# A change to a kernel

A Trainium2 kernel in raw Bass. Each change is traced through the code before it is run; then its result is given, and at the end why.

## The inputs

The reference program's inputs, by name, type and shape:

~~~text
L0_attn_hidden_states: float32 [8, 512, 128]
L0_attn_Wq: float32 [128, 128]
L0_attn_Wk: float32 [128, 128]
L0_attn_Wv: float32 [128, 128]
L0_attn_Wlr: float32 [32, 128]
L0_attn_Wg: float32 [128, 128]
L0_attn_Wo: float32 [128, 128]
L0_attn_cq: float32 [128, 4]
L0_attn_ck: float32 [128, 4]
L0_attn_cv: float32 [128, 4]
L0_attn_W_in_init: float32 [1, 4, 16, 8]
L0_attn_W_out_init: float32 [1, 4, 16, 8]
L0_attn_ln_g: float32 [8]
L0_attn_ln_b: float32 [8]
L0_ffn_W_router: float32 [8, 128]
L0_ffn_W_gate: float32 [8, 512, 128]
L0_ffn_W_up: float32 [8, 512, 128]
L0_ffn_W_down: float32 [8, 128, 512]
L1_attn_in_proj_w: float32 [128, 512]
L1_attn_conv_w: float32 [256, 1, 4]
L1_attn_conv_b: float32 [256]
L1_attn_x_proj_w: float32 [256, 96]
L1_attn_dt_proj_w: float32 [64, 256]
L1_attn_dt_proj_b: float32 [256]
L1_attn_A_log: float32 [256, 16]
L1_attn_D_param: float32 [256]
L1_attn_out_proj_w: float32 [256, 128]
L1_ffn_gate_w: float32 [128, 8]
L1_ffn_gate_b: float32 [8]
L1_ffn_w1: float32 [8, 128, 512]
L1_ffn_b1: float32 [8, 512]
L1_ffn_w2: float32 [8, 512, 128]
L1_ffn_b2: float32 [8, 128]
~~~

## The kernel

This version passes the check below. Parts that the changes do not touch are left out, as marked.

~~~python
from contextlib import ExitStack
import concourse.bass as bass
from concourse import mybir
F32 = mybir.dt.float32
BF16 = mybir.dt.bfloat16
I32 = mybir.dt.int32
U32 = mybir.dt.uint32
ALU = mybir.AluOpType
ACT = mybir.ActivationFunctionType
AX_X = mybir.AxisListType.X
P = 128
B, L, D = 8, 512, 128
T = B * L
NT = T // P
G4 = NT // 4
H, HD, DI, CH = 16, 8, 4, 16
NCH = L // CH
E = 8
F = 512
FC = F // P
CONV = 4
TILES_A = 2 * T // P + E
CAP = int(1.25 * T / E)
CT = CAP // P
DIN, NS, DTR = 256, 16, 64
XD = DTR + 2 * NS
GD = DIN // P
TPS = 3
ROUTED_STEPS = TILES_A // TPS
FIRST = 3
AFTER = FIRST + ROUTED_STEPS
SPLIT = 3 * P
PARTS = ((0, SPLIT), (SPLIT, L))
EPS = 1e-5
SKIP = 1 << 20
def bc(ap, axis, n):
    a = ap.unsqueeze(axis)
    shape = list(a.shape)
    shape[axis] = n
    return a.broadcast_to(shape)
def flat(a):
    return a if len(a.shape) == 2 else a.rearrange("p a b -> p (a b)") if len(a.shape) == 3 else a.rearrange("p a b c -> p (a b c)")
class Region:
    def __init__(self, tile):
        self.cols, self.at = flat(tile), 0
    def take(self, *shape):
        n = 1
        for s in shape:
            n *= s
        a = self.cols[:, self.at:self.at + n]
        self.at += n
        assert self.at <= self.cols.shape[1]
        if len(shape) == 2:
            a = a.rearrange("p (a b) -> p a b", a=shape[0])
        if len(shape) == 3:
            a = a.rearrange("p (a b c) -> p a b c", a=shape[0], b=shape[1])
        return a
class Order:
    def __init__(self, eng, sem):
        self.eng, self.sem, self.base, self.n = eng, sem, 0, 0
    def mark(self, ins):
        self.n += 1
        ins.then_inc(self.sem, 1)
        return self.n
    def wait(self, n=None):
        n = self.n if n is None else n
        v = self.base + n
        self.eng.wait_ge(self.sem, v)
    def link(self, ins):
        self.mark(ins)
        self.wait()
    def loop(self, c, first, per):
        self.base, self.n = c * per + first, 0
    def end(self, first, per, trips):
        assert self.n == per, (self.n, per)
        self.base, self.n = first + per * trips, 0
    def total(self):
        return self.base + self.n
def build(nc, d):
    with ExitStack() as ctx:
        def sb(name, shape, dt=F32):
            return ctx.enter_context(nc.sbuf_tensor(name, shape, dt))
        def sem(name):
            return ctx.enter_context(nc.semaphore(name))
        def dram(name, shape):
            return nc.dram_tensor(name, shape, F32).ap()
        qkv_scr = dram("qkv_scr", [3, P, T])
        lr_scr = dram("lr_scr", [2 * H, T])
        o_scr = [dram(f"o_scr{n}", [B * H, HD * (hi - lo)]) for n, (lo, hi) in enumerate(PARTS)]
        slots_x = dram("slots_x", [TILES_A * P, D])
        slots_y = dram("slots_y", [TILES_A * P, D])
        slots_x1 = dram("slots_x1", [E * CAP, D])
        slots_y1 = dram("slots_y1", [E * CAP, D])
        bc_scr = dram("bc_scr", [2 * 2 * NS, L])
        ps = ctx.enter_context(nc.psum_tensor("ps", [P, 8, 512], F32))
        ident = sb("ident", [P, P])
        upper = sb("upper", [P, P])
        ones = sb("ones", [P, P])
        iota_e = sb("iota_e", [P, E])
        iota_t = sb("iota_t", [P, TILES_A])
        first_of_e = sb("first_of_e", [P, E, NT])
        x = sb("x", [P, NT, D])
        xn = sb("xn", [P, NT, D])
        xnT = sb("xnT", [P, T])
        stats = sb("stats", [P, NT, 6])
        mv = sb("mv", [P, NT, 2])
        rstd = sb("rstd", [P, NT])
        wproj = sb("wproj", [P, 4 * P])
        wlr = sb("wlr", [P, 2 * H])
        wo = sb("wo", [P, D])
        taps = sb("taps", [P, 3, CONV])
        ln_gb = sb("ln_gb", [P, 2])
        wrt = sb("wrt", [P, E])
        wg_a = sb("wg_a", [P, E * F])
        wu_a = sb("wu_a", [P, E * F])
        wd_a = sb("wd_a", [P, E * FC * D])
        cv = sb("cv", [P, 4, L])
        gateT = sb("gateT", [P, T])
        K = sb("K", [P, HD, L])
        V = sb("V", [P, HD, L])
        Q = sb("Q", [P, HD, L])
        O = sb("O", [P, HD, L])
        nrm = sb("nrm", [P, 2, L])
        LR = sb("LR", [P, 2, L])
# ... lines 125 to 139 left out
            def __init__(self, tile):
                r = Region(tile)
                self.lg, self.mask, self.rank, self.keep = (r.take(NT, E) for _ in range(4))
                self.oh, self.prod = (r.take(2, NT, E) for _ in range(2))
                self.tot, self.inc = (r.take(E, NT) for _ in range(2))
                self.rest = r
# ... lines 146 to 149 left out
        TMP = xnT[:].rearrange("p (e t) -> p e t", e=HD)
# ... lines 151 to 158 left out
        LZ = r.take(2, L)
        PP = r.take(2 * DI, CH, HD)
        PQ = r.take(HD, DI, CH)
        SC, CS = r.take(DI * HD, CH + 1), r.take(DI * HD, CH + 1)
        EK, EQ = r.take(DI, CH), r.take(DI, CH)
        VV = r.take(2, HD * CH)
        r = Region(LZ)
        OP = r.take(DI, HD, CH)
# ... lines 167 to 173 left out
        def group_tiles(g):
            k, half = groups[g]
            return [4 * b + k for b in range(4 * half, 4 * half + 4)]
        def by_group(a, g):
            k, half = groups[g]
            return a.rearrange("p (b k) c -> p k b c", k=4)[:, k, 4 * half:4 * half + 4, :]
        def oT_of(g):
            k, half = groups[g]
            n, at = (0, k * P) if k < 3 else (1, 0)
            return oT[n][:, 4 * half:4 * half + 4, at:at + P], gate_bt[:, 4 * half:4 * half + 4, k * P:(k + 1) * P]
        X = sb("X", [P, 2 * DI * HD])
        r = Region(wproj[:])
        KK, VC = r.take(2 * CH, HD), r.take(CH, HD)
        WI, WO = sb("WI", [P, 2, DI * HD]), sb("WO", [P, 2, DI * HD])
        MK, MQ, ZK, ZQ = (sb(n, [P, CH]) for n in ("MK", "MQ", "ZK", "ZQ"))
        M2, M3, Z2, Z3 = (sb(n, [P, 2 * DI]) for n in ("M2", "M3", "Z2", "Z3"))
        GR = sb("GR", [P, 4, DI * HD])
# ... lines 191 to 217 left out
        def c_rows(c):
            return c_later if c else c_first
        yT1 = xgT1
        y1_first = K[:].rearrange("p e t -> p (e t)").rearrange("p (i c) -> p i c", c=D)
        def dA(k):
            return (dA_near, dA_far)[k // 4 % 2][:, k % 4, :]
# ... lines 224 to 349 left out
        PIECES = 14
        NCU = 3 * B
        ZEROED = 16 * (TILES_A // 4 + E * CAP // (4 * P))
        def since(eng, s, v):
            if not (isinstance(v, int) and v <= 0):
                eng.wait_ge(s, v)
        LAST = B - 1
        LAST_ORDER = (0, 1, 4, 5, 6, 2, 3, 7)
        def own(c):
            return c in (0, LAST)
        def product(c, g, n):
            if n < 0:
                c, n = c - 1, n + NS
            if own(c):
                return (own_g0, own_g1)[g], (NS if c else 0) + n + 1
            return (yc_ready, yc_g1_ready)[g], (c - 1) * NS + n + 1
        UNITS = NS // 2 + 1
        def units(c):
            return NS if own(c) else UNITS
        def units_before(c):
            return NS + (c - 1) * UNITS if c else 0
        def unit_ready(c, u):
            if own(c):
                return product(c, 1, u)
            if u < UNITS - 2:
                return y_paired, (c - 1) * (UNITS - 2) + u + 1
            return product(c, 1, u + NS - UNITS)
        def piece_units(c, n):
            if own(c):
                return ()
            twice = (2, 11, 13) if c <= 4 else (11, 13)
            q = (c - 1) * 19 - max(c - 5, 0) + n + sum(m < n for m in twice)
            return (q, q + 1) if n in twice else (q,)
        def in_bank(r, g):
            return (6, 7, 7, 6)[g] if r == 0 else 7 if (r, g) == (1, 1) else 6
        def delta_bank(r, g):
            return 6 if r else 7 - g
        def pq_of(eng, c):
            return eng.tensor_tensor(PQ, bc(Q[:, :, bass.ds(c * CH, CH)], 2, DI),
                                     bc(WI[:, 1, :].rearrange("p (D e) -> p e D", D=DI), 3, CH), ALU.mult)
        def op_of(eng):
            return eng.tensor_tensor(OP, bc(EQ, 2, HD), CS.rearrange("p (D e) l -> p D e l", D=DI)[:, :, :, 1:CH + 1], ALU.mult)
        block = ctx.enter_context(nc.Block())
        @block.sync
        def _(sp):
# ... lines 395 to 403 left out
            def heads_load(b):
                for w, dst in ((1, K), (2, V), (0, Q)):
                    cu = 3 * b + w
                    sp.wait_ge(stored[cu % 4], 16 * (cu // 4 + 1))
                    sp.dma_start(dst[b * H:(b + 1) * H, :, :],
                                 qkv_scr[w].rearrange("(h e) (b t) -> b h e t", h=H, b=B)[b]).then_inc(heads_loaded, 16)
                sp.wait_ge(lr_stored[b % 2], 16 * (b // 2 + 1))
                sp.dma_start(LZ[b * H:(b + 1) * H, :, :],
                             lr_scr.rearrange("(h j) (b t) -> b h j t", h=H, b=B)[b]).then_inc(heads_loaded, 16)
# ... lines 413 to 448 left out
            def turn(n):
                lo, hi = PARTS[n]
                sp.wait_ge(o_ready, n + 1)
                sp.dma_start(o_scr[n].rearrange("p (e t) -> p e t", e=HD), O[:, :, lo:hi]).then_inc(o_stored, 16)
                sp.wait_ge(o_stored, 16 * (n + 1))
                sp.dma_start(oT[n], o_scr[n].rearrange("(b h) (e t) -> (h e) b t", h=H, e=HD)).then_inc(oT_loaded, 16)
            turn(0)
            sp.wait_ge(o_ps, NCH + 1)
            for g in range(4):
                sp.dma_start(x[:, 8 * g:8 * g + 8, :],
                             d["x"].rearrange("(i p) c -> p i c", p=P)[:, 8 * g:8 * g + 8, :]).then_inc(x_loaded, 16)
            turn(1)
            def expert_loads(e, k):
                sp.dma_start(w_e1[k], d["w_e1"][bass.ds(e * P, P), :]).then_inc(e1_loaded[k], 16)
                sp.dma_start(flat(w_e2[k]), d["w_e2"][:, bass.ds(e * FC * D, FC * D)]).then_inc(e1_loaded[k], 16)
                sp.dma_start(xg1[k], slots_x1[bass.ds(e * CAP, CAP), :].rearrange("(i p) c -> p i c", p=P)).then_inc(e1_loaded[k], 16)
            def expert_store(e):
                sp.wait_ge(moe_out, e * PIECES + PIECES)
                sp.dma_start(slots_y1[bass.ds(e * CAP, CAP), :].rearrange("(i p) c -> p i c", p=P), yg1).then_inc(y1_stored, 16)
            def bc_store(r):
                sp.wait_ge(xd_copied, r + 1)
                sp.dma_start(bc_scr[2 * NS * (r % 2):2 * NS * (r % 2 + 1), :], xd1[DTR:XD, :]).then_inc(bc_stored, 16)
            def b_load(c, q):
                if q == 0:
                    sp.wait_ge(bc_stored, 16 * (c + 1))
                since(sp, b_used, c * NS + 2 * q - 2)
                pair = bc_scr.rearrange("(q n) t -> q (n t)", n=2)
                at = NS * (c % 2) + q
                sp.dma_start(b_rows[:, 2 * (q % 2):2 * (q % 2) + 2, :].rearrange("p n t -> p (n t)"),
                             pair[at:at + 1, :].partition_broadcast(P).rearrange("p o t -> p (o t)")).then_inc(b_loaded[q % 2], 16)
            def c_load(c, q):
                if q == 0:
                    sp.wait_ge(bc_stored, 16 * (c + 1))
                if 4 * c + q >= 2:
                    sp.wait_ge(*product(c, 1, 4 * q - 5))
                four = bc_scr.rearrange("(q n) t -> q (n t)", n=4)
                at = NS // 2 * (c % 2) + NS // 4 + q
                sp.dma_start(c_rows(c)[:, 4 * (q % 2):4 * (q % 2) + 4, :].rearrange("p n t -> p (n t)"),
                             four[at:at + 1, :].partition_broadcast(P).rearrange("p o t -> p (o t)")).then_inc(c_loaded[q % 2], 16)
# ... lines 488 to 524 left out
        def _(pool):
# ... lines 526 to 550 left out
            def scatter(lo, hi):
                for i in range(lo, hi):
                    for j in range(2):
                        pool.indirect_dma_start(out=slots_x, out_offset=bass.IndirectOffsetOnAxis(ap=sl_put[:, j, i:i + 1], axis=0),
                                                in_=xn[:, i, :], in_offset=None).then_inc(scattered, 16)
            tiles_before = NT // 2 - 2
            scatter(0, tiles_before)
            for c in range(FIRST):
                pool.wait_ge(rec_k, c + 1)
                scatter(tiles_before + (NT - tiles_before) * c // FIRST, tiles_before + (NT - tiles_before) * (c + 1) // FIRST)
            def q_product(c):
                pool.wait_ge(p3_ready, c)
                pool.wait_ge(q_ps, c)
                pq_of(pool, c).then_inc(pq_ready, 1)
            def o_product(c):
                pool.wait_ge(qh_ready, c + 1)
                pool.wait_ge(o_ps, c + 1)
                op_of(pool).then_inc(op_ready, 1)
            q_product(FIRST)
            with pool.Fori(FIRST, AFTER - 1) as c:
                o_product(c)
                q_product(c + 1)
            o_product(AFTER - 1)
            q_product(AFTER)
            def gather(lo, hi):
                for i in range(lo, hi):
                    for j, dst in enumerate((xn[:], xnT[:].rearrange("p (i c) -> p i c", c=D))):
                        pool.indirect_dma_start(out=dst[:, i, :], out_offset=None, in_=slots_y,
                                                in_offset=bass.IndirectOffsetOnAxis(ap=sl_put[:, j, i:i + 1], axis=0)
                                                ).then_inc(y_gathered[i // 4], 16)
            for k in range(TPS):
                pool.wait_ge(y_stored[k], 16 * (ROUTED_STEPS + 1))
            beside = 5
            for c in range(AFTER, NCH - 1):
                gather(beside * (c - AFTER), beside * (c - AFTER) + 2)
                o_product(c)
                q_product(c + 1)
                gather(beside * (c - AFTER) + 2, beside * (c + 1 - AFTER))
            gather(beside * (NCH - 1 - AFTER), NT)
            for g in range(G4):
                pool.wait_ge(y_gathered[g], 16 * 8)
            pool.wait_ge(slots_ready, 2)
            pool.wait_ge(xn_ready, 2 * NT)
            for i in range(NT):
                for j in range(2):
                    pool.indirect_dma_start(out=slots_x1, out_offset=bass.IndirectOffsetOnAxis(ap=sl_put[:, j, i:i + 1], axis=0),
                                            in_=xn[:, i, :], in_offset=None, bounds_check=E * CAP - 1,
                                            oob_is_err=False).then_inc(scattered1, 16)
            def delta_sum(r, s, g):
                pool.wait_ge(sp_log, r * GD + (g + 1))
                pool.tensor_tensor(del1[s][:, g, :], del1[s][:, g, :], sp1[:, g, :], ALU.add).then_inc(delta_ready, 1)
            def delta_h(r, s, g):
                pool.wait_ge(delta_ready, r * GD + (g + 1))
                pool.tensor_tensor(dh1[s][:, g, :], del1[s][:, g, :], h1[s][:, g, :], ALU.mult).then_inc(dh_made, 1)
# ... lines 605 to 648 left out
        def _(pe):
            pe.wait_ge(consts_ready, 6)
            def logits(layer, tiles, w):
                for i in tiles:
                    m = pe.matmul(ps[:, logit_bank[layer], i * E:(i + 1) * E], xnT[:, i * P:(i + 1) * P], w, start=True, stop=True)
                return m
            def ranks(layer):
                pe.wait_ge(mask_ready, layer + 1)
                mk = route[layer].mask.rearrange("p i e -> p (i e)")
                pe.matmul(ps[:, rank_bank[layer], 0:NT * E], upper[:], mk, start=True, stop=True).then_inc(ranks_ps, 1)
                pe.matmul(ps[:, logit_bank[layer], 0:NT * E], ones[:], mk, start=True, stop=True).then_inc(ranks_ps, 1)
# ... lines 660 to 686 left out
            def xg_T(c, k):
                pe.wait_ge(xg_loaded[k], c * 16 - (FIRST - 1) * 16)
                since(pe, y_copied, c * TPS - FIRST * TPS + (k - 2))
                pe.transpose(ps[:, 0, 0:P], xg[:, k, :], ident[:]).then_inc(xg_used, 1)
            def up(c, k):
                n0 = c * TPS - FIRST * TPS
                off = pe.value_load(texp_i[0:1, bass.ds(n0 + k, 1)], min_val=0, max_val=(E - 1) * F)
                pe.wait_ge(xgT_copied, n0 + (k + 1))
                pe.matmul(ps[:, 1 + 2 * k, :], xgT[:, k, :], wg_a[:, bass.ds(off, F)], start=True, stop=True).then_inc(gu_ps, 1)
                pe.matmul(ps[:, 2 + 2 * k, :], xgT[:, k, :], wu_a[:, bass.ds(off, F)], start=True, stop=True).then_inc(gu_ps, 1)
            def hid_T(c, k):
                pe.wait_ge(hid_ready, c * TPS - FIRST * TPS + (k + 1))
                for f in range(FC):
                    t = pe.transpose(ps[:, 1 + 2 * k, f * P:(f + 1) * P], hid[:, k, f * P:(f + 1) * P], ident[:])
                t.then_inc(hidT_ps, 1)
            def down(c, k):
                n0 = c * TPS - FIRST * TPS
                off = pe.value_load(texp_i[0:1, bass.ds(n0 + k, 1)], min_val=0, max_val=(E - 1) * F)
                pe.wait_ge(hidT_copied, n0 + (k + 1))
                pe.wait_ge(y_copied, n0 + (k + 1))
                for f in range(FC):
                    m = pe.matmul(ps[:, 0, 0:D], hidT[:, k, f * P:(f + 1) * P],
                                  wd_a[:, bass.ds(off + f * D, D)], start=(f == 0), stop=(f == FC - 1))
                m.then_inc(y_ps, 1)
            def q_sums(c, lo, hi):
                if lo == 0:
                    pe.wait_ge(pq_ready, c + 1)
                    pe.wait_ge(o_copied, c + 1)
                for e in range(lo, hi):
                    m = pe.matmul(ps[:, 7, 0:DI * CH], ident[:], PQ[:, e, :, :], start=(e == 0), stop=(e == HD - 1))
                if hi == HD:
                    m.then_inc(q_ps, 1)
            def o_sums(c):
                pe.wait_ge(op_ready, c + 2)
                for r in range(DI):
                    m = pe.matmul(ps[:, 7, 0:HD * CH], ident[:], OP[:, r, :, :], start=(r == 0), stop=(r == DI - 1))
                m.then_inc(o_ps, 1)
            def step(c, here, before=False, after=False):
                if here:
                    xg_T(c, 2)
                if before:
                    hid_T(c - 1, 2)
                q_sums(c, 0, 4)
                if before:
                    down(c - 1, 2)
                if here:
                    up(c, 2)
                q_sums(c, 4, HD)
                for k in range(2):
                    if after:
                        xg_T(c + 1, k)
                    if here:
                        hid_T(c, k)
                        down(c, k)
                    if after:
                        up(c + 1, k)
                    if k == 0:
                        o_sums(c)
            with pe.Fori(0, FIRST - 1) as c:
                step(c, False)
            step(FIRST - 1, False, after=True)
            step(FIRST, True, after=True)
            with pe.Fori(FIRST + 1, AFTER - 1) as c:
                step(c, True, before=True, after=True)
            step(AFTER - 1, True, before=True)
            def over_e(a, bank, n):
                for e in range(HD):
                    m = pe.matmul(ps[:, bank, 0:n], ident[:], a[:, e, :], start=(e == 0), stop=(e == HD - 1))
                return m
            def o_mean(n, bank):
                lo, hi = PARTS[n]
                pe.wait_ge(o_copied, hi // CH + 1)
                over_e(O[:, :, lo:hi], bank, hi - lo).then_inc(o_mean_ps, 1)
            def o_variance(n, bank):
                lo, hi = PARTS[n]
                pe.wait_ge(o_squared, n + 1)
                over_e(o_sq[:, :, 0:hi - lo], bank, hi - lo).then_inc(o_var_ps, 1)
            def attention_out(g):
                pe.wait_ge(oT_ready, g + 1)
                a = oT_of(g)[0]
                for j in range(4):
                    m = pe.matmul(ps[:, group_bank[g], j * P:(j + 1) * P], a[:, j, :], wo[:], start=True, stop=True)
                m.then_inc(s_ps, 1)
            def turn(g):
                pe.wait_ge(xn_ready, NT + 4 * g + 4)
                pe.wait_ge(s_used, g + 1)
                for j, i in enumerate(group_tiles(g)):
                    t = pe.transpose(ps[:, group_bank[g], j * P:(j + 1) * P], xn[:, i, :], ident[:])
                t.then_inc(xnT_ps, 1)
            def route_group(g):
                pe.wait_ge(xnT_copied, G4 + g + 1)
                m = logits(1, group_tiles(g), w_rt1)
                if g == G4 - 1:
                    m.then_inc(logits_ps, 1)
            o_mean(0, 1)
            step(AFTER, False, before=True)
            o_variance(0, 2)
            for c in range(AFTER + 1, NCH - 1):
                step(c, False)
            for g in range(6):
                attention_out(g)
            step(NCH - 1, False)
            o_mean(1, 0)
            o_variance(1, 7)
            pe.wait_ge(w1_loaded, 16 * N_W1)
            for g in range(G4):
                turn(g)
                if g >= 1:
                    route_group(g - 1)
                if g == 3:
                    attention_out(6)
                    attention_out(7)
            route_group(G4 - 1)
            def piece(q):
                e, p = divmod(q, PIECES)
                k = e % 2
                if p == 0:
                    pe.wait_ge(e1_loaded[k], 48 * (e // 2 + 1))
                since(pe, moe_out, q)
                bank = ps[:, 7, :]
                if p < 2:
                    for i in range(4 * p, min(4 * p + 4, CT)):
                        m = pe.transpose(bank[:, (i % 4) * P:(i % 4 + 1) * P], xg1[k][:, i, :], ident[:])
                elif p < 10:
                    f, half = divmod(p - 2, 2)
                    m = pe.matmul(bank[:, 0:CAP // 2], w_e1[k][:, f * P:(f + 1) * P],
                                  xgT1[:, half * (CAP // 2):(half + 1) * (CAP // 2)], start=True, stop=True)
                elif p < 12:
                    half = p - 10
                    for f in range(FC):
                        m = pe.matmul(bank[:, 0:CAP // 2], w_e2[k][:, f, :],
                                      hid1[:, f, half * (CAP // 2):(half + 1) * (CAP // 2)], start=(f == 0), stop=(f == FC - 1))
                else:
                    for i in range(4 * (p - 12), min(4 * (p - 12) + 4, CT)):
                        m = pe.transpose(bank[:, (i % 4) * D:(i % 4 + 1) * D], yT1[:, i * P:(i + 1) * P], ident[:])
                m.then_inc(moe_ps, 1)
            def inner(r, g):
                bank = ps[:, in_bank(r, g), :]
                if g < GD:
                    for sh in range(CONV):
                        m = pe.matmul(bank[:, sh:L], w_cv[:, CONV - 1 - sh, g * P:(g + 1) * P], xnT[:, r * L:(r + 1) * L - sh],
                                      start=(sh == 0), stop=(sh == CONV - 1))
                else:
                    m = pe.matmul(bank, w_inp[:, g * P:(g + 1) * P], xnT[:, r * L:(r + 1) * L], start=True, stop=True)
                m.then_inc(inp_ps, 1)
            def low_rank(r, s):
                pe.wait_ge(h1_ready, r * GD + GD)
                for g in range(GD):
                    m = pe.matmul(ps[0:XD, 6, :], w_x1[:, g, :], h1[s][:, g, :], start=(g == 0), stop=(g == GD - 1))
                m.then_inc(xd_ps, 1)
            def delta(r, g):
                pe.matmul(ps[:, delta_bank(r, g), :], w_dt1[0:DTR, g * P:(g + 1) * P], xd1[0:DTR, :], start=True, stop=True).then_inc(dl_ps, 1)
            def sum_g0(c, n):
                if n == 0:
                    since(pe, s1_copied, c)
                pe.wait_ge(*product(c, 0, n))
                pe.matmul(ps[:, 4, :], ident[:], yc_g0[:, n % 4, :], start=(n == 0), stop=(n == NS - 1)).then_inc(y0_used, 1)
            def sum_g1(c, u):
                pe.wait_ge(*unit_ready(c, u))
                pe.matmul(ps[:, 5, :], ident[:], yo_g1[(units_before(c) + u) % 3], start=(u == 0), stop=(u == units(c) - 1)).then_inc(y1_used, 1)
            def skip(c, s, g):
                if c == 0 and g == 0:
                    pe.wait_ge(diag_ready, GD)
                pe.matmul(ps[:, 4 + g, :], d_diag[g], h1[s][:, g, :], start=False, stop=False)
            def last_sums(c, n):
                if own(c):
                    sum_g1(c, NS - 2 + n)
                else:
                    for u in ((UNITS - 3, UNITS - 2), (UNITS - 1,))[n]:
                        sum_g1(c, u)
                sum_g0(c, NS - 2 + n)
            def out_proj(c, s):
                pe.wait_ge(yt_ready, c * GD + GD)
                for j in range(4):
                    for g in range(GD):
                        m = pe.matmul(ps[:, 4, j * D:(j + 1) * D], res1[s][:, g, j * P:(j + 1) * P], w_o1[:, g, :], start=(g == 0), stop=(g == GD - 1))
                m.then_inc(s1_ps, 1)
            def row(c, s):
                t = 1 - s
                r, r2 = c + 1, c + 2
                each = {4: (0, 1), 5: (2, 3), **{n: (n - 2,) for n in range(6, NS)}}
                pairs = {n: (n // 2 - 2,) for n in range(4, NS, 2)}
                for n in range(NS):
                    now = piece_units(c, n)
                    if n < 2 and c:
                        last_sums(c - 1, n)
                    if n == 3 and c:
                        out_proj(c - 1, t)
                    for m in each.get(n, ()):
                        sum_g0(c, m)
                    if now:
                        piece(now[0])
                    for u in (each if own(c) else pairs).get(n, ()):
# ... lines 880 to 928 left out
        def _(act):
# ... lines 930 to 939 left out
            def silu(cu):
                act.wait_ge(conv_done, cu + 1)
                act.activation(cv[:, cu % 4, :], cv[:, cu % 4, :], ACT.Silu).then_inc(silu_done, 1)
# ... lines 943 to 976 left out
            def xT(c, k):
                act.wait_ge(xg_used, c * TPS - (FIRST * TPS - k - 1))
                act.activation(xgT[:, k, :], ps[:, 0, 0:P], ACT.Copy).then_inc(xgT_copied, 1)
            def silu_gate(c, k):
                act.wait_ge(gu_ps, c * (2 * TPS) - (FIRST * 2 * TPS - 2 * k - 1))
                act.activation(th[:, k, :], ps[:, 1 + 2 * k, :], ACT.Silu).then_inc(gate_silu, 1)
            def hT(c, k):
                act.wait_ge(hidT_ps, c * TPS - (FIRST * TPS - k - 1))
                act.activation(hidT[:, k, :], ps[:, 1 + 2 * k, :], ACT.Copy).then_inc(hidT_copied, 1)
            def y(c, k):
                act.wait_ge(y_ps, c * TPS - (FIRST * TPS - k - 1))
                act.wait_ge(y_stored[k], c * 16 - (FIRST - 1) * 16)
                act.activation(yg[:, k, :], ps[:, 0, 0:D], ACT.Copy).then_inc(y_copied, 1)
            def o_copy(c):
                act.wait_ge(o_ps, c + 2)
                act.activation(O[:, :, bass.ds(c * CH, CH)], ps[:, 7, 0:HD * CH].rearrange("p (d l) -> p d l", d=HD), ACT.Copy).then_inc(o_copied, 1)
            def packed(a, c, n):
                return a[:, :, bass.ds(c * CH, n * CH)].rearrange("p e t -> p t e")
            def step(c, here, before=False, after=False, start=False, last=False, early=None, late=None):
                def exp(t, ready, done, scale=1.0):
                    act.wait_ge(ready, c + 1)
                    act.activation(t, t, ACT.Exp, scale=scale).then_inc(done, 1)
                if start:
                    exp(E3[:, DI:2 * DI, :], rec_3, exp_3, temper)
                else:
                    exp(E3, rec_3, exp_3, temper)
                exp(EK, rec_k, exp_k)
                if not start:
                    o_copy(c - 1)
                if before:
                    y(c - 1, 1)
                if here:
                    xT(c, 2)
                if before:
                    hT(c - 1, 2)
                if not last:
                    act.activation(VC, packed(V, c, 1), ACT.Copy).then_inc(v_packed, 1)
                    act.activation(KK, packed(K, c, 2), ACT.Copy).then_inc(k_packed, 1)
                if before:
                    y(c - 1, 2)
                if here:
                    act.preload_act_table(ACT.Silu)
                    for k in range(TPS):
                        silu_gate(c, k)
                    act.preload_act_table(ACT.Exp)
                if early:
                    early()
                if not last:
                    exp(E2, rec_2, exp_2, temper)
                if after:
                    xT(c + 1, 0)
                exp(EQ, rec_q, exp_q)
                if here:
                    hT(c, 0)
                if not last:
                    act.activation(VV.rearrange("p j (e l) -> p e j l", e=HD),
                                   V[:, :, bass.ds(c * CH, 2 * CH)].rearrange("p e (j l) -> p e j l", j=2), ACT.Copy).then_inc(v_pair, 1)
                if here:
                    y(c, 0)
                if after:
                    xT(c + 1, 1)
                if here:
                    hT(c, 1)
                if late:
                    late()
            step(0, False, start=True)
            with act.Fori(1, FIRST - 1) as c:
                step(c, False)
            step(FIRST - 1, False, after=True)
            step(FIRST, True, after=True)
            with act.Fori(FIRST + 1, AFTER - 1) as c:
                step(c, True, before=True, after=True)
            step(AFTER - 1, True, before=True)
            def o_square(n):
                lo, hi = PARTS[n]
                act.wait_ge(o_centred, n + 1)
                act.activation(o_sq[:, :, 0:hi - lo], O[:, :, lo:hi], ACT.Square).then_inc(o_squared, 1)
            def o_deviation(n):
                lo, hi = PARTS[n]
                act.wait_ge(o_var, n + 1)
                act.activation(nrm[:, 0, lo:hi], nrm[:, 0, lo:hi], ACT.Sqrt).then_inc(o_root, 1)
            def first_deviation():
                act.preload_act_table(ACT.Sqrt)
                o_deviation(0)
                act.preload_act_table(ACT.Exp)
            def oT_scale(gs):
                for g in gs:
                    act.wait_ge(oT_loaded, 16 * (g // 6 + 1))
                    a = oT_of(g)[0]
                    act.activation(a, a, ACT.Identity, scale=ln_gb[:, 0:1], bias=ln_gb[:, 1:2]).then_inc(oT_scaled, 1)
            def decay_rates():
                act.wait_ge(w1_loaded, 16 * N_W1)
                o.link(act.activation(a_neg, a_neg, ACT.Exp))
                o.link(act.activation(a_neg, a_neg, ACT.Copy, scale=-1.0))
            step(AFTER, False, before=True, late=lambda: o_square(0))
            step(AFTER + 1, False, early=first_deviation)
            step(AFTER + 2, False, early=decay_rates, late=lambda: oT_scale(range(6)))
            step(AFTER + 3, False)
            step(NCH - 1, False, last=True)
            o_copy(NCH - 1)
            def mix_silus(gs):
                for g in gs:
                    act.wait_ge(mix_ready, g + 1)
                    v = xn[:, 4 * g:4 * g + 4, :]
                    act.activation(v, v, ACT.Silu).then_inc(mix_silu, 1)
            def ln_root(g):
                act.wait_ge(ln_var, g + 2)
                v = by_group(rstd[:].unsqueeze(2), g)
                act.activation(v, v, ACT.Sqrt).then_inc(ln_std, 1)
            def xnT_copy(g):
                k, half = groups[g]
                act.wait_ge(xnT_ps, G4 + g + 1)
                act.activation(xnT[:].rearrange("p (b k t) -> p k b t", b=B, k=4)[:, k, 4 * half:4 * half + 4, :],
                               ps[:, group_bank[g], :].rearrange("p (b t) -> p b t", b=4), ACT.Copy).then_inc(xnT_copied, 1)
            act.preload_act_table(ACT.Silu)
            mix_silus(range(4))
            o_square(1)
            mix_silus(range(4, G4))
            act.preload_act_table(ACT.Sqrt)
            o_deviation(1)
            ln_root(0)
            ln_root(1)
            xnT_copy(0)
            ln_root(2)
            xnT_copy(1)
            ln_root(3)
            xnT_copy(2)
            ln_root(4)
            oT_scale((6, 7))
            xnT_copy(3)
            ln_root(5)
            xnT_copy(4)
            xnT_copy(5)
            ln_root(6)
            ln_root(7)
            xnT_copy(6)
            xnT_copy(7)
            act.wait_ge(logits_ready, 2)
            act.activation(route[1].lg, route[1].lg, ACT.Exp).then_inc(probs_ready, 1)
            def piece(q):
                e, p = divmod(q, PIECES)
                act.wait_ge(moe_ps, q + 1)
                bank = ps[:, 7, :]
                if p < 2:
                    w = min(4, CT - 4 * p) * P
                    i = act.activation(xgT1[:, 4 * p * P:4 * p * P + w], bank[:, 0:w], ACT.Copy)
                elif p < 10:
                    f, half = divmod(p - 2, 2)
                    i = act.activation(hid1[:, f, half * (CAP // 2):(half + 1) * (CAP // 2)], bank[:, 0:CAP // 2], ACT.Relu,
                                       bias=b_e1[:, e, f:f + 1])
                elif p < 12:
                    half = p - 10
                    i = act.activation(yT1[:, half * (CAP // 2):(half + 1) * (CAP // 2)], bank[:, 0:CAP // 2], ACT.Identity,
                                       bias=b_e2[:, e:e + 1])
                else:
                    w = min(4, CT - 4 * (p - 12))
                    if p == 12:
                        act.wait_ge(y1_stored, 16 * (e + 1))
                    i = act.activation(yg1[:, 4 * (p - 12):4 * (p - 12) + w, :], bank[:, 0:w * D].rearrange("p (i c) -> p i c", c=D), ACT.Copy)
                i.then_inc(moe_out, 1)
            def taps1(r, s, g):
                act.wait_ge(inp_ps, r * (2 * GD) + (g + 1))
                act.activation(h1[s][:, g, :], ps[:, in_bank(r, g), :], ACT.Identity, bias=conv_b1[:, g:g + 1]).then_inc(conv1_done, 1)
            def silu_res(r, s, g):
                act.wait_ge(inp_ps, r * (2 * GD) + (GD + g + 1))
                act.activation(res1[s][:, g, :], ps[:, in_bank(r, GD + g), :], ACT.Silu).then_inc(res_ready, 1)
            def silus(r, s):
                silu_res(r, s, 0)
                for g in range(GD):
                    act.wait_ge(conv1_done, r * GD + (g + 1))
                    act.activation(h1[s][:, g, :], h1[s][:, g, :], ACT.Silu).then_inc(h1_ready, 1)
                silu_res(r, s, 1)
            def xd_copy(r, s):
                act.wait_ge(xd_ps, r + 1)
                since(act, bc_stored, 16 * r)
                act.activation(xd1[0:XD, :], ps[0:XD, 6, :], ACT.Copy).then_inc(xd_copied, 1)
            def softplus_parts(r, s, g):
                act.wait_ge(dl_ps, r * GD + (g + 1))
                act.activation(sp1[:, g, :], ps[:, delta_bank(r, g), :], ACT.Abs, bias=dt_b1[:, g:g + 1]).then_inc(sp_abs, 1)
                act.activation(del1[s][:, g, :], ps[:, delta_bank(r, g), :], ACT.Relu, bias=dt_b1[:, g:g + 1]).then_inc(sp_ready, 1)
            def softplus_exp(r, s):
                for g in range(GD):
                    act.wait_ge(sp_abs, r * GD + (g + 1))
                    act.activation(sp1[:, g, :], sp1[:, g, :], ACT.Exp, scale=-1.0).then_inc(sp_exp, 1)
            def softplus_log(r, s):
                for g in range(GD):
                    act.wait_ge(sp_exp, r * GD + (g + 1))
                    act.activation(sp1[:, g, :], sp1[:, g, :], ACT.Ln, bias=1.0).then_inc(sp_log, 1)
            def decays(c, s, n):
                if n == 0:
                    act.wait_ge(delta_ready, c * GD + GD)
                for g in range(GD):
                    k = GD * n + g
                    since(act, scanned, c * (GD * NS) + (k - 7))
                    act.activation(dA(k), del1[s][:, g, :], ACT.Exp, scale=a_neg[:, g, n:n + 1]).then_inc(dA_ready, 1)
# ... lines 1172 to 1199 left out
            def dh_copy(r, s, g):
                act.wait_ge(dh_made, r * GD + (g + 1))
                since(act, (inject0, b_used)[g], r * NS)
                act.activation(ps[:, 2 + g, :], dh1[s][:, g, :], ACT.Copy).then_inc(dh_ready, 1)
            def s1_copy(c):
                act.wait_ge(s1_ps, c + 1)
                act.activation(s1[:, bass.ds(c * L, L)], ps[:, 4, :], ACT.Copy).then_inc(s1_copied, 1)
# ... lines 1207 to 1222 left out
            def scale(g):
                act.wait_ge(y1_gathered[g], 16 * 8)
                for j, dst in enumerate((y1_first, xnT[:].rearrange("p (i c) -> p i c", c=D))):
                    for i in range(4 * g, 4 * g + 4):
                        a = act.activation(dst[:, i, :], dst[:, i, :], ACT.Copy, scale=w12[:, j, i:i + 1])
                a.then_inc(y1_scaled, 1)
# ... lines 1229 to 1238 left out
        def _(dve):
            o = Order(dve, dve_order)
            tt = dve.tensor_tensor
            def layernorm():
                for i in range(NT):
                    o.mark(dve.bn_stats(stats[:, i, :], x[:, i, :]))
                o.wait()
                for i in range(NT):
                    o.mark(dve.bn_aggr(mv[:, i, :], stats[:, i, :]))
                o.wait()
                dve.tensor_scalar_add(rstd[:], mv[:, :, 1], EPS).then_inc(ln_var, 1)
                dve.wait_ge(ln_std, 1)
                o.link(dve.reciprocal(rstd[:], rstd[:]))
                for i in range(NT):
                    dve.tensor_scalar(xn[:, i, :], x[:, i, :], mv[:, i, 0:1], rstd[:, i:i + 1], ALU.subtract, ALU.mult).then_inc(xn_ready, 1)
# ... lines 1254 to 1352 left out
            def rows(a):
                return bc(a.rearrange("p d l -> p l d"), 1, DI)
            def fast(a):
                return bc(a.rearrange("p (D d) -> p D d", D=DI), 2, CH)
            def by_row(a, e):
                return bc(e, 2, HD), bc(a, 1, DI)
            def keys_of(c):
                return K[:, :, bass.ds(c * CH, CH)]
            red = dve.tensor_reduce
            over_D = lambda a: a.rearrange("p D l -> p l D")
            state = lambda a: a.rearrange("p (D e) -> p D e", D=DI)
            both = lambda a: a.rearrange("p j (D e) -> p (j D) e", D=DI)
            SK = S3[:, DI:2 * DI, :]
            steps_of = lambda a: a.rearrange("p (D e) l -> p D e l", D=DI)
            o.mark(dve.tensor_copy(WI[:, 1, :], X[:, 0:DI * HD]))
            o.wait()
# ... lines 1369 to 1375 left out
            tt(E3[:, DI:2 * DI, :], SK, bc(M3[:, DI:2 * DI], 2, CH), ALU.subtract).then_inc(rec_3, 1)
            def step(c, routed, first=False, last=False, alone=False, early=None, late=None):
                ts = bass.ds(c * CH, CH)
                kc, vc = K[:, :, ts], V[:, :, ts]
                lr_of = lambda j, c: LR[:, j, bass.ds(c * CH, 1)]
                n0 = c * TPS - FIRST * TPS
                def gated(k):
                    if not routed:
                        return
                    dve.wait_ge(gate_silu, n0 + (k + 1))
                    dve.wait_ge(gu_ps, n0 * 2 + (2 * k + 2))
                    tt(hid[:, k, :], th[:, k, :], ps[:, 2 + 2 * k, :], ALU.mult).then_inc(hid_ready, 1)
# ... lines 1388 to 1424 left out
                def q_softmax():
                    dve.wait_ge(q_ps, c + 1)
                    m_q = o.mark(red(MQ[:], ps[:, 7, 0:DI * CH].rearrange("p (D l) -> p l D", D=DI), AX_X, ALU.max))
                    o.wait(m_q)
                    tt(EQ, ps[:, 7, 0:DI * CH].rearrange("p (D l) -> p D l", D=DI), bc(MQ[:], 1, DI), ALU.subtract).then_inc(rec_q, 1)
                def q_sum():
                    dve.wait_ge(exp_q, c + 1)
                    z_q = o.mark(red(ZQ[:], over_D(EQ), AX_X, ALU.add))
                    o.wait(z_q)
                    return o.mark(dve.reciprocal(ZQ[:], ZQ[:]))
                def q_apply(r_q):
                    o.wait(r_q)
                    tt(EQ, EQ, bc(ZQ[:], 1, DI), ALU.mult).then_inc(qh_ready, 1)
                def o_product():
                    dve.wait_ge(qh_ready, c + 1)
                    dve.wait_ge(o_ps, c + 1)
                    op_of(dve).then_inc(op_ready, 1)
                if last:
                    q_softmax()
                    q_apply(q_sum())
                    o_product()
                    return
                o.wait(run)
                o.mark(dve.tensor_copy(WO[:, 0, :], CS[:, :, CH]))
                w_o = o.mark(dve.scalar_tensor_tensor(WO[:, 1, :], GR[:, 3], lr_of(1, c), CS[:, :, CH], ALU.mult, ALU.add))
                dve.wait_ge(v_packed, c + 1)
                o.wait(w_o)
                p_2 = o.mark(tt(PP, bc(VC, 1, 2 * DI), bc(both(WO[:]), 2, CH), ALU.mult))
                o.wait(p_2)
                s_2 = o.mark(red(S2, PP, AX_X, ALU.add))
                o.wait(s_2)
                m_2 = o.mark(red(M2[:], S2, AX_X, ALU.max))
                o.wait(m_2)
                tt(E2, S2, bc(M2[:], 2, CH), ALU.subtract).then_inc(rec_2, 1)
                q_softmax()
                gated(0)
                if late:
                    late()
                dve.wait_ge(exp_2, c + 1)
                z_2 = o.mark(red(Z2[:], E2, AX_X, ALU.add))
                g_2 = o.mark(tt(G2, bc(kc, 1, 2 * DI), bc(E2, 2, HD), ALU.mult))
                o.wait(z_2)
                r_2 = o.mark(dve.reciprocal(Z2[:], Z2[:]))
                q_apply(q_sum())
                o.wait(g_2)
                s_2 = o.mark(red(both(GR[:, 0:2]), G2, AX_X, ALU.add))
                if alone:
                    o_product()
                else:
                    gated(1)
                o.wait(s_2)
                n_2 = o.mark(tt(both(GR[:, 0:2]), both(GR[:, 0:2]), bc(Z2[:], 2, HD), ALU.mult))
                o.wait(n_2)
                w_1 = o.mark(dve.scalar_tensor_tensor(WI[:, 0, :], GR[:, 0], lr_of(0, c), WI[:, 1, :], ALU.mult, ALU.add))
                dve.wait_ge(pq_ready, c + 1)
                o.wait(w_1)
                w_2 = o.mark(dve.scalar_tensor_tensor(WI[:, 1, :], GR[:, 1], lr_of(0, c), WI[:, 0, :], ALU.mult, ALU.add))
                dve.wait_ge(k_packed, c + 1)
                o.wait(w_2)
                k2 = KK.rearrange("p (j l) e -> p j (l e)", j=2)
                tt(PP, bc(k2, 2, DI), bc(both(WI[:]), 2, CH), ALU.mult).then_inc(p3_ready, 1)
                dve.wait_ge(p3_ready, c + 1)
                s_3 = o.mark(red(S3, PP, AX_X, ALU.add))
                o.wait(s_3)
                m_3 = o.mark(red(M3[:], S3, AX_X, ALU.max))
                m_k = o.mark(red(MK[:], over_D(SK), AX_X, ALU.max))
                o.wait(m_k)
                tt(EK, SK, bc(MK[:], 1, DI), ALU.subtract).then_inc(rec_k, 1)
                tt(E3, S3, bc(M3[:], 2, CH), ALU.subtract).then_inc(rec_3, 1)
                gated(2)
            PER_R = PER_P = 30
            step(0, False, first=True, alone=True)
            for lo, hi, routed in ((1, FIRST, False), (FIRST, AFTER, True)):
                first, per = o.total(), PER_R if routed else PER_P
                with dve.Fori(lo, hi) as c:
                    o.loop(c, first - lo * per, per)
                    step(c, routed, alone=not routed)
                o.end(first, per, hi - lo)
            def o_centre(n):
                lo, hi = PARTS[n]
                dve.wait_ge(o_mean_ps, n + 1)
                dve.scalar_tensor_tensor(O[:, :, lo:hi], bc(ps[:, (1, 0)[n], 0:hi - lo], 1, HD), -1.0 / HD, O[:, :, lo:hi],
                                         ALU.mult, ALU.add).then_inc(o_centred, 1)
            def o_var_of(n):
                lo, hi = PARTS[n]
                dve.wait_ge(o_var_ps, n + 1)
                dve.tensor_scalar(nrm[:, 0, lo:hi], ps[:, (2, 7)[n], 0:hi - lo], 1.0 / HD, EPS, ALU.mult, ALU.add).then_inc(o_var, 1)
            def o_scale(n):
                lo, hi = PARTS[n]
                dve.wait_ge(o_root, n + 1)
                o.link(dve.reciprocal(nrm[:, 0, lo:hi], nrm[:, 0, lo:hi]))
                tt(O[:, :, lo:hi], O[:, :, lo:hi], bc(nrm[:, 0, lo:hi], 1, HD), ALU.mult).then_inc(o_ready, 1)
            def gates(gs):
                for g in gs:
                    dve.wait_ge(oT_scaled, g + 1)
                    a, gate = oT_of(g)
                    tt(a, a, gate, ALU.mult).then_inc(oT_ready, 1)
            step(AFTER, False, late=lambda: o_centre(0))
            step(AFTER + 1, False, early=lambda: o_var_of(0), late=lambda: o_scale(0))
            step(AFTER + 2, False)
            step(AFTER + 3, False, late=lambda: gates(range(6)))
            step(NCH - 1, False, last=True)
            o.wait()
            def combine(g):
                a, b2 = xn[:, 4 * g:4 * g + 4, :], xnT[:].rearrange("p (i c) -> p i c", c=D)[:, 4 * g:4 * g + 4, :]
                dve.wait_ge(y_gathered[g], 16 * 8)
                o.mark(tt(a, a, bc(w12[:, 0, 4 * g:4 * g + 4], 2, D), ALU.mult))
                o.link(tt(b2, b2, bc(w12[:, 1, 4 * g:4 * g + 4], 2, D), ALU.mult))
                tt(a, a, b2, ALU.add).then_inc(mix_ready, 1)
            def add_group(g):
                v, xs = by_group(xn[:], g), by_group(x[:], g)
                dve.wait_ge(s_ps, g + 1)
                dve.wait_ge(mix_silu, G4)
                tt(v, v, ps[:, group_bank[g], :].rearrange("p (b c) -> p b c", b=4), ALU.mult).then_inc(s_used, 1)
                dve.wait_ge(s_used, g + 1)
                return o.mark(tt(xs, xs, v, ALU.add))
            def group_stats(g, added):
                o.wait(added)
                for i in group_tiles(g):
                    o.mark(dve.bn_stats(stats[:, i, :], x[:, i, :]))
                o.wait()
                for i in group_tiles(g):
                    o.mark(dve.bn_aggr(mv[:, i, :], stats[:, i, :]))
                o.wait()
                dve.tensor_scalar_add(by_group(rstd[:].unsqueeze(2), g), by_group(mv[:], g)[:, :, 1:2], EPS).then_inc(ln_var, 1)
            def group_norm(g):
                dve.wait_ge(ln_std, g + 2)
                v = by_group(rstd[:].unsqueeze(2), g)
                o.link(dve.reciprocal(v, v))
                for i in group_tiles(g):
                    dve.tensor_scalar(xn[:, i, :], x[:, i, :], mv[:, i, 0:1], rstd[:, i:i + 1], ALU.subtract, ALU.mult).then_inc(xn_ready, 1)
            dve.wait_ge(w1_loaded, 16 * N_W1)
            tt(w_cv, cw_rows, bc(w_inp[:, 0:DIN], 1, CONV), ALU.mult).then_inc(w_cv_ready, 1)
            for g in range(3):
                combine(g)
            o_centre(1)
            for g in range(3, G4):
                combine(g)
            o_var_of(1)
            dve.wait_ge(x_loaded, 128)
            a0 = add_group(0)
            a1 = add_group(1)
            o_scale(1)
            group_stats(0, a0)
            group_stats(1, a1)
            group_norm(0)
            a = add_group(2)
            group_norm(1)
            group_stats(2, a)
            a = add_group(3)
            group_norm(2)
            group_stats(3, a)
            a = add_group(4)
            group_norm(3)
            group_stats(4, a)
            a = add_group(5)
            gates((6, 7))
            group_norm(4)
            group_stats(5, a)
            a6 = add_group(6)
            group_norm(5)
            a7 = add_group(7)
            group_stats(6, a6)
            group_stats(7, a7)
            group_norm(6)
            group_norm(7)
            dispatch(1)
            def finish(c, s):
                dve.wait_ge(y1_used, units_before(c) + units(c))
                dve.wait_ge(y0_used, c * NS + NS)
                for g in range(GD):
                    tt(res1[s][:, g, :], res1[s][:, g, :], ps[:, 4 + g, :], ALU.mult).then_inc(yt_ready, 1)
            def delta_sum(r, s, g):
                dve.wait_ge(sp_log, r * GD + (g + 1))
                tt(del1[s][:, g, :], del1[s][:, g, :], sp1[:, g, :], ALU.add).then_inc(delta_ready, 1)
            def delta_h(r, s, g):
                dve.wait_ge(delta_ready, r * GD + (g + 1))
                tt(dh1[s][:, g, :], del1[s][:, g, :], h1[s][:, g, :], ALU.mult).then_inc(dh_made, 1)
            def row(c, s):
                t = 1 - s
                r, r2 = c + 1, c + 2
                st = lambda n, g: (st_g0, st_g1)[g][:, n % 2, :]
                dBu = lambda g: ps[:, g, :]
                def inject(n, g):
                    if g == 0 and n % 2 == 0:
                        dve.wait_ge(b_loaded[n // 2 % 2], 16 * (4 * c + n // 4 + 1))
                    if n == 0:
                        dve.wait_ge(dh_ready, c * GD + (g + 1))
                    since(dve, scanned, c * (GD * NS) + (GD * (n - 1) + g + 1))
                    tt(dBu(g), ps[:, 2 + g, :], b_rows[:, n % 4, :], ALU.mult).then_inc((inject0, b_used)[g], 1)
                def scan(n, g):
                    k = GD * n + g
                    dve.wait_ge(dA_ready, c * (GD * NS) + (k + 1))
                    dve.wait_ge((inject0, b_used)[g], c * NS + (n + 1))
                    if c or n >= 2:
                        dve.wait_ge(*product(c, g, n - 2))
                    dve.tensor_tensor_scan(st(n, g), dA(k), dBu(g), 0.0, ALU.mult, ALU.add).then_inc(scanned, 1)
                def own_products(n):
                    if n % 4 == 0:
                        dve.wait_ge(c_loaded[n // 4 % 2], c * 32 + (n // 8 * 16 + 16))
                    cn = c_rows(c)[:, n % 8, :]
                    dve.wait_ge(scanned, c * (GD * NS) + (GD * n + 2))
                    since(dve, y0_used, c * NS + (n - 3))
                    tt(yc_g0[:, n % 4, :], st(n, 0), cn, ALU.mult).then_inc(own_g0, 1)
                    since(dve, y1_used, units_before(c) + n - 2)
                    tt(yo_g1[(units_before(c) + n) % 3], st(n, 1), cn, ALU.mult).then_inc(own_g1, 1)
# ... lines 1631 to 1664 left out
def host(inputs):
# ... lines 1666 to 1674 left out
    r["ln_gb"] = c(np.stack([np.tile(a["L0_attn_ln_g"], H), np.tile(a["L0_attn_ln_b"], H)], axis=1))
    st = np.concatenate([a[n][0].transpose(1, 0, 2).reshape(H, DI * HD) for n in ("L0_attn_W_in_init", "L0_attn_W_out_init")], axis=1)
    r["state0"] = c(np.tile(st, (B, 1)))
# ... lines 1678 to 1681 left out
    r["w_in1"] = c(a["L1_attn_in_proj_w"])
    rows = lambda m: c(m.reshape(GD, P, -1).transpose(1, 0, 2).reshape(P, -1))
    for n, k in (("w_x1", "x_proj_w"), ("w_o1", "out_proj_w"), ("conv_b1", "conv_b"),
                 ("dt_b1", "dt_proj_b"), ("d_1", "D_param"), ("a_log", "A_log")):
# ... lines 1686 to 1695 left out
def kernel(**inputs):
    import numpy as _np
    import concourse.bacc as _bacc
    from concourse.bass_utils import run_bass_kernel_spmd as _run
    nc = _bacc.Bacc("TRN2", target_bir_lowering=False, num_devices=1)
    arrays, d = {}, {}
    for name, a in host(inputs).items():
        arrays[f"in_{name}"] = a
        d[name] = nc.dram_tensor(f"in_{name}", a.shape, mybir.dt.from_np(a.dtype), kind="ExternalInput").ap()
    d["out"] = nc.dram_tensor("out_0_dram", (T, D), F32, kind="ExternalOutput").ap()
# ... lines 1706 to 1709 left out
~~~

## The check

Each version is built for the chip and then run in the instruction-level simulator with its race detector on. The run must end, and the outputs must be finite and agree with the reference within bounds. A version can fail by a data race, a semaphore race, a deadlock, NaN or inf, wrong values, a read of memory that it has not written, or a refusal by the build. The simulator fills memory that was never written with NaN and refuses most reads of bytes that still belong to an earlier tile.

## Change 1, to the kernel above

~~~diff
--- before.py
+++ after.py
@@ -27,7 +27,7 @@
 GD = DIN // P
 TPS = 3
 ROUTED_STEPS = TILES_A // TPS
-FIRST = 3
+FIRST = 4
 AFTER = FIRST + ROUTED_STEPS
 SPLIT = 3 * P
 PARTS = ((0, SPLIT), (SPLIT, L))
@@ -783,10 +783,10 @@
             o_variance(0, 2)
             for c in range(AFTER + 1, NCH - 1):
                 step(c, False)
+            step(NCH - 1, False)
+            o_mean(1, 0)
             for g in range(6):
                 attention_out(g)
-            step(NCH - 1, False)
-            o_mean(1, 0)
             o_variance(1, 7)
             pe.wait_ge(w1_loaded, 16 * N_W1)
             for g in range(G4):
@@ -1071,7 +1071,6 @@
             step(AFTER, False, before=True, late=lambda: o_square(0))
             step(AFTER + 1, False, early=first_deviation)
             step(AFTER + 2, False, early=decay_rates, late=lambda: oT_scale(range(6)))
-            step(AFTER + 3, False)
             step(NCH - 1, False, last=True)
             o_copy(NCH - 1)
             def mix_silus(gs):
@@ -1522,8 +1521,8 @@
             step(AFTER, False, late=lambda: o_centre(0))
             step(AFTER + 1, False, early=lambda: o_var_of(0), late=lambda: o_scale(0))
             step(AFTER + 2, False)
-            step(AFTER + 3, False, late=lambda: gates(range(6)))
             step(NCH - 1, False, last=True)
+            gates(range(6))
             o.wait()
             def combine(g):
                 a, b2 = xn[:, 4 * g:4 * g + 4, :], xnT[:].rearrange("p (i c) -> p i c", c=D)[:, 4 * g:4 * g + 4, :]
~~~

### Trace

1. Hunks in order.
- `FIRST = 3` becomes 4. With TILES_A = 72 and TPS = 3, ROUTED_STEPS stays 24, so AFTER moves from 27 to 28; NCH stays 32.
- PE: `step(NCH - 1, False)` and `o_mean(1, 0)` (banks 7 and 0) now precede `attention_out(0..5)` (group banks, `oT_ready`, `s_ps`).
- ACT: `step(AFTER + 3, False)` is removed.
- DVE: `step(AFTER + 3, ..., late=gates(range(6)))` is removed, and `gates(range(6))` runs after the last step.

2. Does each engine still cover chunks 0 to 31 once? PE: Fori 0..2, 3, 4, Fori 5..26, 27, 28, range(29, 31) giving 29 and 30, then 31. ACT: 0, Fori 1..2, 3, 4, Fori 5..26, 27, then 28, 29, 30, 31. DVE: 0, loop 1..3, loop 4..27, then 28, 29, 30, 31. Pool: `q_product(4)`, Fori 4..26, `o_product(27)`, `q_product(28)`, then 28..30, ending with `q_product(31)`. The DVE makes the last O product under `last`. The removed calls would have repeated chunk 31, so the coverage is exact.

3. Do the routed semaphore values follow? `xg_T(4,0)` waits for `xg_loaded` at 64 - 48 = 16; `silu_gate(4,0)` for `gu_ps` at 24 - 23 = 1; `y(4,0)` for `y_ps` at 1. In the middle, c = 15, `gated(0)` uses n0 = 33 and waits for 34. At c = 27, n0 = 69, and k = 2 waits for 72, the tile count. DVE order bases: 3 trips of 30, then 24 of 30, through `o.loop` and `o.end`. The loads inside the left-out sync lines cannot be checked.

4. Can the extra plain step starve the scatters? 18 tiles split at 0, 4, 9, 13, 18, covering 14..31. The last part waits for `rec_k` at 4, raised at the end of DVE step 2. PE needs those tiles only in step 3 with `after=True`, and DVE step 2 does not wait on PE step 3. No cycle appears.

5. Gathers: 5 tiles at each of 28, 29, 30, so 0..14; `gather(beside * (31 - 28), NT)` does 15..31. All 32 tiles and both slots are covered, giving each `y_gathered[g]` 8 increments of 16.

6. Part 0 normalisation: `o_mean(0, 1)` waits for `o_copied` 25, long past at step 28. DVE centres in 28, forms the variance and scales in 29, and raises `o_ready` to 1. Sync loads oT[0]; ACT scales it at the end of step 30. Nothing in that chain waits on later work.

7. Could the moved gates and attention products deadlock? DVE finishes step 31 and waits for `oT_scaled` 1..6, already queued on ACT before its step 31. PE runs `o_sums(31)`, raising `o_ps` to 33; ACT `o_copy(31)` raises `o_copied` to 33, and `o_mean(1, 0)` proceeds. PE then waits for `oT_ready`, which DVE supplies before `combine`. `o_variance(1, 7)` waits for `o_squared` 2, reached after `mix_silus(range(4))` and `o_centre(1)`; neither needs `s_ps`. The order closes.

8. Bank question: could attention output destroy the mean in bank 0 before `o_centre(1)` reads it? The old order wrote bank 0 by `o_mean` and bank 7 by step 31 after groups 0..5 and before `add_group` read them, with no wait between. A passing version therefore holds those groups outside banks 0 and 7. Bank 1 and bank 2 readers of part 0 finish before `o_ready` 1, hence before `oT_ready`.

9. The newly exposed overlap is the x reload, released by `o_ps, NCH + 1`. Formerly groups 0..5 were read by PE before that increment; now the products come after it. Does oT[0] lie in x? Its allocation is left out. The scratch LZ, PP, PQ, SC, CS, EK, EQ, VV totals 4032 columns, beside a 4096-column x, and the reload wait is exactly the last OP read. That fits the scratch lying in x, leaving no room for the 3072 columns of oT[0], which is live alongside it. The gate view has the shape of gateT, its own tensor.

10. Do the Pool gathers now meet oT? Tiles 15..31 may run beside gates and products. Formerly tiles 20..31 were issued without waiting for `attention_out`, and earlier ones beside oT's load and scaling, so an overlap would already have raced. Gates use no `Order` marks, so the following `o.wait()` is unaffected.

11. Forecast: a pass. The riskiest access is gates and attention reads beside the x reload, closed as far as printed by the `o_ps, NCH + 1` wait guarding scratch that fills x. The remaining risk is the unseen placement of oT and the left-out sync loads.

Verdict before the run: it passes the check (chance of passing: 86 in 100).

### Result

The version passed the check. It also gave the right result on a Trainium2 chip.

## Why change 1 passed

A near version deadlocked:

~~~text
DeadlockException: Deadlock detected!
simulate(): machine quiescent with 57 timeline(s) still parked — deadlock:
  core 0 I-1087: parked on SemWait { wait: SyncWait { sync_type: semaphore, id: 139, ant_name: Some("slots_ready"), wait_mode: sem_ge_imm, wait_value: Some(2), wait_reg: None }, receive_overhead_ns: 8 }
  core 0 I-306: parked on SemWait { wait: SyncWait { sync_type: semaphore, id: 157, ant_name: Some("o_ps"), wait_mode: sem_ge_imm, wait_value: Some(33), wait_reg: None }, receive_overhead_ns: 0 }
[cut]
~~~

From that version to this one:

~~~diff
--- before.py
+++ after.py
@@ -784,8 +784,8 @@
             for c in range(AFTER + 1, NCH - 1):
                 step(c, False)
+            step(NCH - 1, False)
+            o_mean(1, 0)
             for g in range(6):
                 attention_out(g)
-            step(NCH - 1, False)
-            o_mean(1, 0)
             o_variance(1, 7)
             pe.wait_ge(w1_loaded, 16 * N_W1)
~~~

The riskiest place is the PE order around `step(NCH - 1, False)`. The DVE now runs `gates(range(6))`, which raises `oT_ready`, only after its own `step(NCH - 1, False, last=True)`. The `if last:` branch of that step begins with `q_softmax`, which waits for `q_ps` at 32, raised by the PE's `q_sums(31)`.

This version puts the PE's `step(NCH - 1, False)` before `attention_out`. `q_ps` therefore reaches 32, the DVE finishes and reaches the gates, and `oT_ready` follows.

In the near version the PE entered `attention_out(0)` first. It waited for `oT_ready` at 1, while the DVE waited for `q_ps` at 32: a cycle. The printed message names later victims. `o_ps` at 33 is awaited by sync's `sp.wait_ge(o_ps, NCH + 1)`, and only `o_sums(31)` raises it. ACT's `o_copy(NCH - 1)` has the same wait, but ACT stops before it, at `exp(EQ, rec_q, exp_q)`, because the DVE raises `rec_q` to 32 only after its `q_ps` wait. `slots_ready` at 2 is awaited by Pool; its second increment likely comes from `dispatch(1)`, whose body is not printed. The `oT_ready` and `q_ps` waits are likely among the cut lines.

The rule comes from the code: each engine's waits stand in its program order. The kernel before the change was safe with the old PE order because its gates ran as `late` of `step(AFTER + 3, ...)`, chunk 30.

The trace in hindsight. The forecast was right, and step 7 decided it: PE finishes chunk 31 before it waits for `oT_ready`. It did not name the essential edge, the DVE's `q_ps` wait at 32, or say that the old PE order would now deadlock. The recounts hold: 72 tiles, waits of 34 and 72, scatter cuts 0, 4, 9, 13, 18, and 4032 scratch columns. Step 9's placement of scratch in `x` and step 8's group banks rest on left-out lines or inference. The simulator and chip results support no harmful overlap in this version, but do not confirm the inferred addresses. The doubt over left-out sync loads is settled for these runs.

To carry over. When work that signals another engine is moved past a step, check that the waiting engine issues everything that step needs before its wait on the moved signal. Here the DVE gates moved past chunk 31, so the PE's chunk 31 had to precede `attention_out`.
